# Two relational graph convolution layers followed by a graph attention layer

A Trainium2 kernel in raw Bass, and a series of changes to it. Each change is traced through the code, then its result is given.

The asserts fix the sizes: 25 node tiles of 128 rows, `GROUPS` = 104 groups of four edge chunks, `EC` = 400 edge columns and `YC` = 4 product pieces per tile. PE transposes tiles, multiplies them by the relation and root weights, and builds a count histogram and an edge permutation by accumulating one-hot products in PSUM. ScalarE copies PSUM results out and scales one-hot lanes, VectorE normalises, counts and places edges and adds summed rows into their tiles, Pool copies tiles to PE's feed and gathers rows by indirect DMA, and SP loads inputs and stores rows. Each engine runs its own program over rings of slots, and only semaphore counts such as `y_prod`, `root_out`, `hist_ready` and `perm_hi` order one engine against another.

## The inputs

The reference program's inputs, by name, type and shape:

~~~text
x: float32 [3125, 256]
src: int32 [50000]
dst: int32 [50000]
edge_type_8: int32 [50000]
L0_gnn_W1: float32 [8, 256, 256]
L0_gnn_Wroot1: float32 [256, 256]
L0_gnn_b1: float32 [256]
L0_gnn_W2: float32 [8, 256, 256]
L0_gnn_Wroot2: float32 [256, 256]
L0_gnn_b2: float32 [256]
L1_gnn_W: float32 [256, 64]
L1_gnn_Wl: float32 [4, 64]
L1_gnn_Wr: float32 [4, 64]
L1_gnn_b: float32 [64]
~~~

## The kernel

This version passes the check below. Parts that the changes do not touch are left out, as marked.

~~~python
from contextlib import ExitStack
import numpy as np
import concourse.bass as bass
from concourse import mybir
F32 = mybir.dt.float32
F16 = mybir.dt.float16
I32 = mybir.dt.int32
U8 = mybir.dt.uint8
ALU = mybir.AluOpType
ACT = mybir.ActivationFunctionType
PE = mybir.EngineType.PE
DVE = mybir.EngineType.DVE
P = 128
SHIFT = 7
def build_gnn(nc, x, src, dst, etype, W1, Wroot1, b1, W2, Wroot2, b2, Wg, Wl, Wr, bg, out):
    N, D = x.shape
    E = src.shape[0]
    R = W1.shape[0]
    OD, HEADS = Wg.shape[1], Wl.shape[0]
    TILES = -(-N // P)
    TAIL = N - (TILES - 1) * P
    KH = D // P
    EP = next(p for p in range(P, 0, -1) if E % p == 0)
    EC = E // EP
    CHUNKS = -(-(E // P + TILES) // 16) * 16
    GROUPS = CHUNKS // 4
    TURNS = GROUPS // 4
    PLAIN_TURNS = 2
    assert TILES % 5 == 0 and TILES == GROUPS // 4 - 1 and GROUPS % 8 == 0 and EC % 16 == 0
    assert CHUNKS >= EC and CHUNKS >= E // P + TILES and CHUNKS <= 512
    assert KH == 2 and HEADS * OD == D
    YC = R * D // 512
    BESIDE = {PLAIN_TURNS: ("hist", 2, 0), PLAIN_TURNS + 1: ("hist", 3, 2 * 5 * YC),
              PLAIN_TURNS + 2: ("perm", 3, 0)}
    PERM_BESIDE = 3 * 5 * YC
    assert PLAIN_TURNS + 3 == TILES // 5 and 5 * 5 * YC == EC // 4 and PERM_BESIDE % 4 == 0
    HC = TILES * R
    TW = OD + HEADS
    AW = D + HEADS
    EPS_LN, EPS_ROW, SLOPE = 1e-5, 1e-12, 0.2
    y_dram = nc.dram_tensor("y_rows", (TILES * P * R, D), F32, kind="Internal").ap()
    tab_dram = nc.dram_tensor("attention_rows", (TILES * P, TW), F32, kind="Internal").ap()
    y_tiles = y_dram.rearrange("(t p r) d -> p t (r d)", p=P, r=R)
    tab_tiles = tab_dram.rearrange("(t p) c -> p t c", p=P)
    with ExitStack() as ctx:
        def sb(name, shape, dt):
            return ctx.enter_context(nc.sbuf_tensor(name, shape, dt))
        def sem(name):
            return ctx.enter_context(nc.semaphore(name))
        bank = [ctx.enter_context(nc.psum_tensor(f"bank{i}", [P, 512], F32)) for i in range(6)]
        turn16 = [ctx.enter_context(nc.psum_tensor(f"turn16_{i}", [P, 1024], F16)) for i in range(2)]
        root_ps, turn_ps, count_ps, hist_ps = bank[2:6]
        perm_ps = [t[:, :].bitcast(F32) for t in turn16]
        iota16 = sb("iota16", [P, 512], F16)
        iota4 = sb("iota4", [P, P, 4], F16)
# ... lines 56 to 163 left out
        def at_least(eng, s, value):
            if not (isinstance(value, int) and value <= 0):
                eng.wait_ge(s, value)
        def turns(eng, step, lag, count=GROUPS, ring=4, peel=0):
            first = peel or (2 if lag >= 2 else 1)
            for i in range(first):
                for q in range(ring):
                    step(i, q)
            with eng.Fori(first, count // ring) as i:
                for q in range(ring):
                    step(i, q)
            for q in range(lag):
                step(count // ring, q)
        def item(i, q, lag, count=GROUPS, ring=4):
            i2, q2 = i + (q - lag) // ring, (q - lag) % ring
            there = not isinstance(i, int) or 0 <= ring * i2 + q2 < count
            return there, ring * i2 + q2, i2, q2
        def tile_ids(engine, o, g):
            _, ids = nc.values_load_multi_w_load_instructions(
                o.tid[0:1, bass.ds(4 * g, 4)], engines=[engine], min_val=0, max_val=TILES - 1,
                skip_runtime_bounds_check_because="the ids are clamped to TILES - 1 when they are made")
            return ids
        def node_tile(t, width=D):
            return bass.ds(t * width, width)
        def block_numbers(q, n, blocks, first):
            at = first + (q * YC + n) * blocks
            return range(at, at + blocks)
        block = ctx.enter_context(nc.Block())
        @block.sync
        def _(sp):
            sp.dma_start(dst_i[:, :], dst.rearrange("(p c) -> p c", p=EP)).then_inc(e_in, 16)
            sp.dma_start(src_i[:, :], src.rearrange("(p c) -> p c", p=EP)).then_inc(e_in, 16)
            sp.dma_start(et_i[:, :], etype.rearrange("(p c) -> p c", p=EP)).then_inc(e_in, 16)
            sp.wait_ge(const_done, 1)
            sp.dma_start(xb[:, 0:(TILES - 1) * D].rearrange("p (t d) -> p t d", d=D),
                         x[0:(TILES - 1) * P, :].rearrange("(t p) d -> p t d", p=P)).then_inc(x_in, 16)
            sp.dma_start(xb[0:TAIL, (TILES - 1) * D:], x[(TILES - 1) * P:, :]).then_inc(x_in, 16)
            def load_weights(W, Wroot, done):
                for k in range(KH):
                    sp.dma_start(w_sb[:, k, :].rearrange("p (r e) -> p r e", r=R),
                                 W[:, k * P:(k + 1) * P, :].rearrange("r p e -> p r e")).then_inc(done, 16)
                sp.dma_start(wroot_sb[:, :, :], Wroot.rearrange("(k p) e -> p k e", p=P)).then_inc(done, 16)
            load_weights(W1, Wroot1, w1_in)
            sp.dma_start(bias1[:, :], b1.unsqueeze(0).broadcast_to([P, D])).then_inc(b_in, 16)
            sp.dma_start(bias2[:, :], b2.unsqueeze(0).broadcast_to([P, D])).then_inc(b_in, 16)
            sp.dma_start(biasg[:, :], bg.unsqueeze(0).broadcast_to([P, OD])).then_inc(b_in, 16)
            sp.dma_start(wg_sb[:, :, :], Wg.rearrange("(k p) e -> p k e", p=P)).then_inc(wg_in, 16)
            with nc.allow_non_contiguous_dma(reason="two 64 x 4 matrices, turned"):
                sp.dma_start(head_w[:, OD:OD + HEADS], Wr.rearrange("h o -> o h")).then_inc(wg_in, 16)
                sp.dma_start(head_w[:, OD + HEADS:], Wl.rearrange("h o -> o h")).then_inc(wg_in, 16)
            def store_y(layer):
                with sp.Fori(0, TILES) as t:
                    for n in range(YC):
                        sp.wait_ge(y_out, (t + layer * TILES) * YC + n + 1)
                        sp.dma_start(y_tiles[:, bass.ds(t, 1), n * 512:(n + 1) * 512],
                                     ystage[:, n:n + 1, :]).then_inc(y_stored[n], 16)
            store_y(0)
            sp.wait_ge(root_prod, TILES)
            load_weights(W2, Wroot2, w2_in)
            sp.wait_ge(added1, CHUNKS)
            store_y(1)
            for n in range(5):
                sp.wait_ge(tab_out, (n + 1) * TILES // 5)
                part = slice(n * TILES // 5, (n + 1) * TILES // 5)
                sp.dma_start(tab_tiles[:, part, :], tabst[:, part, :]).then_inc(tab_stored, 16)
            for t in range(0, TILES, 5):
                sp.wait_ge(out_done, t // 5 + 1)
                last = t + 5 >= TILES
                full = TILES - 1 - t if last else 5
                sp.dma_start(out[t * P:(t + full) * P, :].rearrange("(t p) d -> p t d", p=P),
                             xb[:, t * D:(t + full) * D].rearrange("p (t d) -> p t d", d=D)).then_inc(out_stored, 16)
                if last:
                    sp.dma_start(out[(TILES - 1) * P:, :], xb[0:TAIL, (TILES - 1) * D:]).then_inc(out_stored, 16)
            sp.wait_ge(out_stored, 16 * (-(-TILES // 5) + 1))
        @block.gpsimd
        def _(pool):
            pool.iota(iota16[:, :], [[1, 512]], base=0, channel_multiplier=0,
                      allow_small_or_imprecise_dtypes=True).then_inc(pool_const, 1)
            pool.iota(iota4[:, :, :], [[1, P], [0, 4]], base=0, channel_multiplier=0,
                      allow_small_or_imprecise_dtypes=True).then_inc(pool_const, 1)
            pool.iota(lane_no[:, :], [[1, 1]], base=0, channel_multiplier=1,
                      allow_small_or_imprecise_dtypes=True).then_inc(pool_const, 1)
            def feed_tiles(phase):
                def step(i, q):
                    t = 5 * i + q
                    if phase != 1:
                        pool.wait_ge(normed, t + 1 + phase // 2 * TILES)
                    at_least(pool, turned, t - 4 + phase * TILES)
                    pool.tensor_copy(feed[:, q, :], acc[:, node_tile(t)]).then_inc(fed, 1)
                turns(pool, step, 0, TILES, 5)
            def gather(layer, o, table, ring, used):
                def place(q, g):
                    pool.tensor_copy(idx_ring[:, 4 * q:4 * q + 4], o.idx[:, bass.ds(4 * g, 4)]).then_inc(idx_placed, 1)
                def step(i, q):
                    g = 8 * i + q
                    at_least(pool, used, g - 3)
                    pool.wait_ge(idx_placed, g + 1 + layer * (GROUPS + 1))
                    pool.sem_inc(pool_passed, 1)
                    for u in range(4):
                        if u == 2:
                            place((q + 1) % 8, g + 1)
                        s = 4 * (q % 4) + u
                        pool.indirect_dma_start(
                            out=ring[:, s, :], out_offset=None, in_=table,
                            in_offset=bass.IndirectOffsetOnAxis(ap=idx_ring[:, 4 * q + u:4 * q + u + 1], axis=0),
                        ).then_inc(landed[s], 16)
                place(0, 0)
                turns(pool, step, 0, GROUPS, 8)
            feed_tiles(0)
            pool.wait_ge(order_done, 1)
            for n in range(YC):
                pool.wait_ge(y_stored[n], 16 * TILES)
            gather(0, by_dst, y_dram, rows, summed1)
            pool.wait_ge(added1, CHUNKS)
            feed_tiles(1)
            for n in range(YC):
                pool.wait_ge(y_stored[n], 32 * TILES)
            gather(1, by_dst, y_dram, rows, summed2)
            feed_tiles(2)
            pool.wait_ge(order_done, 2)
            pool.wait_ge(tab_stored, 80)
            gather(2, by_src, tab_dram, arows, rhs_done)
            for n in range(5):
                pool.wait_ge(plus_done, n + 1)
                xs = xb[:, 5 * n * D:5 * (n + 1) * D]
                pool.tensor_tensor(xs, xs, expo[:, (n % 2) * 5 * D:(n % 2 + 1) * 5 * D], ALU.add).then_inc(out_done, 1)
        @block.tensor
        def _(pe):
            def turn_tile(i, q, phase):
                there, t, _, tq = item(i, q, 0, TILES, 5)
                if there:
                    pe.wait_ge(fed, t + 1 + phase * TILES)
                    at_least(pe, hT_done, t + phase * TILES)
                    for k in range(KH):
                        last = pe.transpose(turn_ps[:, k * P:(k + 1) * P], feed[:, tq, k * P:(k + 1) * P], ident[:, :])
                    last.then_inc(turned, 1)
            def product_tile(i, q, layer, beside=None):
                there, t, _, tq = item(i, q, 1, TILES, 5)
                if there:
                    pe.wait_ge(hT_done, t + 1 + layer * TILES)
                    for n in range(YC):
                        at_least(pe, y_out, (t + layer * TILES) * YC + n - 1)
                        for k in range(KH):
                            last = pe.matmul(bank[n % 2][:, :], hT[:, tq, k * P:(k + 1) * P],
                                             w_sb[:, k, n * 512:(n + 1) * 512], start=(k == 0), stop=(k == KH - 1))
                        last.then_inc(y_prod, 1)
                        if beside:
                            beside(n)
                    at_least(pe, root_out, t + layer * TILES)
                    for k in range(KH):
                        last = pe.matmul(root_ps[:, 0:D], hT[:, tq, k * P:(k + 1) * P], wroot_sb[:, k, :],
                                         start=(k == 0), stop=(k == KH - 1))
                    last.then_inc(root_prod, 1)
            def histogram(c4, b):
                pe.wait_ge(hist_ready, c4 + 1)
                for u in range(4):
                    last = pe.matmul(hist_ps[:, 0:HC], lanes[:, b, :, u], wide[:, 4 * b + u, 0:HC],
                                     start=False, stop=False, skip_group_check=True)
                last.then_inc(hist_used, 1)
            def permute(c4, b):
                pe.wait_ge(perm_ready, c4 + 1)
                pe.wait_ge(perm_hi, c4 + 1)
                for u in range(4):
                    pe.matmul(perm_ps[0][:, 0:CHUNKS], lanes_hi[:, b, :, u], wide[:, 4 * b + u, :],
                              start=False, stop=False, skip_group_check=True)
                    last = pe.matmul(perm_ps[1][:, 0:CHUNKS], lanes_lo[:, b, :, u], wide[:, 4 * b + u, :],
                                     start=False, stop=False, skip_group_check=True)
                last.then_inc(perm_used, 1)
            def open_sum(ps, width):
                pe.matmul(ps[:, 0:width], zeros16[:, 0:P], zeros16[:, 0:width], start=True, stop=False,
                          skip_group_check=True)
            def sum_counts(n):
                pe.wait_ge(counts_ready, n + 1)
                at_least(pe, counts_read, n)
                pe.matmul(count_ps[:, 0:TILES], ones[0:EP, :], n_in[:, :], start=True, stop=True)
                pe.matmul(count_ps[:, TILES:2 * TILES], before[0:EP, :], n_in[:, :],
                          start=True, stop=True).then_inc(counts_summed, 1)
            pe.wait_ge(const_done, 1)
            sum_counts(0)
            pe.wait_ge(w1_in, 16 * (KH + 1))
            def layer1(i, q):
                turn_tile(i, q, 0)
                product_tile(i, q, 0)
            for q in range(5):
                layer1(0, q)
            with pe.Fori(1, PLAIN_TURNS) as i:
                for q in range(5):
                    layer1(i, q)
            for i, (kind, blocks, first) in BESIDE.items():
                if first == 0:
                    if kind == "hist":
                        open_sum(hist_ps, HC)
                    else:
                        open_sum(perm_ps[0], CHUNKS)
                        open_sum(perm_ps[1], CHUNKS)
                def beside(q, n):
                    for c4 in block_numbers(q, n, blocks, first):
                        (histogram if kind == "hist" else permute)(c4, c4 % 4)
                for q in range(5):
                    turn_tile(i, q, 0)
                    product_tile(i, q, 0, lambda n: beside(q, n))
            layer1(TILES // 5, 0)
            with pe.Fori(PERM_BESIDE // 4, GROUPS // 4) as i:
                for b in range(4):
                    permute(4 * i + b, b)
            pe.wait_ge(rcnt_done, 1)
            pe.wait_ge(order_done, 1)
            def turn_hot(g, gq, ready, read_out, done):
                pe.wait_ge(ready, g + 1)
                at_least(pe, read_out, g - 1)
                for u in range(4):
                    last = pe.transpose(turn16[gq % 2][:, u * P:(u + 1) * P], hot16[:, 4 * gq + u, :], ident16[:, :])
                last.then_inc(done, 1)
            def look_up(g, gq, ids, table, width, ready, used, done):
                pe.wait_ge(ready, g + 1)
                at_least(pe, used, g - 1)
                for u in range(4):
                    last = pe.matmul(bank[4 + gq % 2][:, u * width:(u + 1) * width],
                                     hotT[:, gq % 2, u * P:(u + 1) * P], table[:, node_tile(ids[u], width)],
                                     start=True, stop=True)
                last.then_inc(done, 1)
            def sum_rows(g, gi, gq, layer, ready, added, done):
                pe.wait_ge(ready, g + 1)
                at_least(pe, added, 4 * (g - 1))
                for u in range(4):
                    s = 4 * gq + u
                    pe.wait_ge(landed[s], 16 * (gi + 1 + layer * TURNS))
                    last = pe.matmul(bank[2 * (gq % 2) + u // 2][:, (u % 2) * D:(u % 2 + 1) * D],
                                     hot[:, s, :], rows[:, s, :], start=True, stop=True)
                last.then_inc(done, 1)
            def step1(i, q):
                there, g, _, gq = item(i, q, 0)
                if there:
                    turn_hot(g, gq, hot_ready, hotT_done, turnT)
                there, g, _, gq = item(i, q, 1)
                if there:
                    look_up(g, gq, tile_ids(PE, by_dst, g), rcnt, R, hotT_done, picked, looked)
                there, g, gi, gq = item(i, q, 3)
                if there:
                    sum_rows(g, gi, gq, 0, hot_w, added1, summed1)
            turns(pe, step1, 3)
            pe.wait_ge(w2_in, 16 * (KH + 1))
            def layer2(i, q):
                turn_tile(i, q, 1)
                product_tile(i, q, 1)
# ... lines 409 to 417 left out
            def step2(i, q):
                there, g, gi, gq = item(i, q, 1)
                if there:
                    sum_rows(g, gi, gq, 1, hot2, added2, summed2)
                    permute(g + GROUPS, gq)
# ... lines 423 to 443 left out
            def step3(i, q):
# ... lines 445 to 454 left out
                if there:
                    look_up(g, gq, tile_ids(PE, by_src, g), el_tab, HEADS, hotT3, z_done, looked3)
                there, g, _, gq = item(i, q, 0)
                if there:
                    turn_hot(g, gq, hot3, hotT3, turnT3)
            turns(pe, step3, 4)
        @block.scalar
        def _(act):
            def square_roots(n):
                act.wait_ge(stats_done, n + 1)
                act.activation(rstd[:, :], mv[:, :, 1], ACT.Sqrt, bias=eps_col[:, 0:1]).then_inc(sqrt_done, 1)
            def turned_out(i, q, phase):
                there, t, _, tq = item(i, q, 0, TILES, 5)
                if there:
                    act.wait_ge(turned, t + 1 + phase * TILES)
                    if phase < 2:
                        at_least(act, root_prod, t - 4 + phase * TILES)
                    else:
                        at_least(act, x1_prod, t - 4)
                    act.activation(hT[:, tq, :], turn_ps[:, 0:D], ACT.Relu).then_inc(hT_done, 1)
            def pieces_out(i, q, layer, beside=None):
                there, t, _, tq = item(i, q, 1, TILES, 5)
                if there:
                    for n in range(YC):
                        if beside:
                            beside(n)
                        act.wait_ge(y_prod, (t + layer * TILES) * YC + n + 1)
                        at_least(act, y_stored[n], 16 * (t + layer * TILES))
                        act.activation(ystage[:, n, :], bank[n % 2][:, :], ACT.Copy).then_inc(y_out, 1)
                    act.wait_ge(root_prod, t + 1 + layer * TILES)
                    act.activation(acc[:, node_tile(t)], root_ps[:, 0:D], ACT.Copy).then_inc(root_out, 1)
            def high_lanes(g, b, o, before_):
                act.wait_ge(perm_lane, g + before_ + 1)
                for u in range(4):
                    last = act.activation(lanes_hi[:, b, :, u], lanes[:, b, :, u], ACT.Copy,
                                          scale=o.hi[:, bass.ds(4 * g + u, 1)])
                last.then_inc(perm_hi, 1)
            act.wait_ge(const_done, 1)
            square_roots(0)
            def layer1(i, q):
                turned_out(i, q, 0)
                pieces_out(i, q, 0)
            for q in range(5):
                layer1(0, q)
            with act.Fori(1, PLAIN_TURNS + 2) as i:
                for q in range(5):
                    layer1(i, q)
            _, blocks, first = BESIDE[PLAIN_TURNS + 2]
            def beside(q, n):
                for c4 in block_numbers(q, n, blocks, first):
                    high_lanes(c4, c4 % 4, by_dst, 0)
            for q in range(5):
                turned_out(PLAIN_TURNS + 2, q, 0)
                pieces_out(PLAIN_TURNS + 2, q, 0, lambda n: beside(q, n))
            layer1(TILES // 5, 0)
            with act.Fori(PERM_BESIDE // 4, GROUPS // 4) as i:
                for b in range(4):
                    high_lanes(4 * i + b, b, by_dst, 0)
            def hot_turned(g, gq, turned_, used):
                act.wait_ge(turned_, g + 1)
                at_least(act, used, g - 1)
                return act.activation(hotT[:, gq % 2, :], turn16[gq % 2][:, 0:512], ACT.Copy)
            def step1(i, q):
                there, g, _, gq = item(i, q, 0)
                if there:
                    hot_turned(g, gq, turnT, looked).then_inc(hotT_done, 1)
                there, g, _, gq = item(i, q, 2)
                if there:
                    act.wait_ge(picked, g + 1)
                    at_least(act, summed1, g - 3)
                    for u in range(4):
                        last = act.activation(hot[:, 4 * gq + u, :], hot16[:, 4 * gq + u, :], ACT.Copy,
                                              scale=weight[:, bass.ds(4 * g + u, 1)])
                    last.then_inc(hot_w, 1)
            turns(act, step1, 2)
            def layer2(i, q):
                turned_out(i, q, 1)
                pieces_out(i, q, 1)
            turns(act, layer2, 1, TILES, 5)
            turns(act, lambda i, q: high_lanes(4 * i + q, q, by_src, GROUPS), 0)
            square_roots(1)
            def table_rows(i, q):
                turned_out(i, q, 2)
                there, t, _, tq = item(i, q, 1, TILES, 5)
                if there:
                    act.wait_ge(x1_prod, t + 1)
                    at_least(act, tab_prod, t - 4)
                    act.activation(x1T[:, tq, :], bank[0][0:OD, 0:P], ACT.Copy).then_inc(x1_out, 1)
            turns(act, table_rows, 1, TILES, 5, 2)
            def step3(i, q):
                there, g, _, gq = item(i, q, 2)
                if there:
                    act.wait_ge(z_done, g + 1)
                    at_least(act, summed3, 4 * (g - 3))
                    act.activation(arhs[:, 4 * gq:4 * gq + 4, D:AW], zbuf[:, gq, :, :], ACT.Exp).then_inc(e_done, 1)
                    act.activation(hot[:, 4 * gq:4 * gq + 4, :], hot16[:, 4 * gq:4 * gq + 4, :],
                                   ACT.Copy).then_inc(hot3_w, 1)
                there, g, _, gq = item(i, q, 0)
                if there:
                    hot_turned(g, gq, turnT3, looked3).then_inc(hotT3, 1)
            turns(act, step3, 2)
            for n in range(5):
# ... lines 557 to 563 left out
                act.wait_ge(below, 2 * n + 2)
                act.activation(e5, e5, ACT.Copy, bias=-1.0).then_inc(exp_done, 1)
        @block.vector
        def _(dve):
            linked = [0]
            def link(ins):
                linked[0] += 1
                ins.then_inc(dve_link, 1)
                dve.wait_ge(dve_link, linked[0])
            def norm_tiles(n):
                with dve.Fori(0, TILES) as t:
                    dve.bn_stats(stats[:, bass.ds(t, 1), :].rearrange("p a b -> p (a b)"), xb[:, node_tile(t)])
                link(dve.drain())
                for t in range(TILES):
                    dve.bn_aggr(mv[:, t, :], stats[:, t, :])
                link(dve.drain())
                dve.nop().then_inc(stats_done, 1)
                dve.wait_ge(sqrt_done, n + 1)
                link(dve.reciprocal(rstd[:, :], rstd[:, :]))
                with dve.Fori(0, TILES) as t:
                    dve.tensor_scalar(acc[:, node_tile(t)], xb[:, node_tile(t)],
                                      mv[:, bass.ds(t, 1), 0:1].rearrange("p a b -> p (a b)"),
                                      rstd[:, bass.ds(t, 1)], ALU.subtract, ALU.mult).then_inc(normed, 1)
            real = slice(0, EC)
            def conv_row():
                link(dve.scalar_tensor_tensor(out=tmp_i[:, real], in0=src_i[:, :], scalar=float(R), in1=et_i[:, :],
                                              op0=ALU.mult, op1=ALU.add))
                return tmp_i[:, real]
            def count(n, o, key, payload):
                link(dve.tensor_scalar(tmp_i[:, real], key, SHIFT, None, ALU.arith_shift_right))
                link(dve.tensor_copy(tile_f[:, real], tmp_i[:, real]))
                at_least(dve, counts_summed, n)
                for k in range(TILES):
                    dve.tensor_scalar(o.member[:, k, :], tile_f[:, :], float(k), None, ALU.is_equal, ALU.add,
                                      accum_out=n_in[:, k:k + 1])
                link(dve.drain())
                dve.nop().then_inc(counts_ready, 1)
                link(dve.tensor_scalar(low_i[:, real], key, P - 1, None, ALU.bitwise_and))
                if n == 0:
                    link(dve.tensor_copy(low16[:, real], low_i[:, real]))
                    link(dve.scalar_tensor_tensor(out=tile_rel[:, real], in0=tile_f[:, real], scalar=float(R),
                                                  in1=et_i[:, :], op0=ALU.mult, op1=ALU.add))
                row = payload()
                link(dve.tensor_scalar(tmp2_i[:, real], row, 4, None, ALU.arith_shift_right))
                link(dve.tensor_copy(o.hi[:, real], tmp2_i[:, real]))
                link(dve.tensor_scalar(tmp2_i[:, real], row, 15, None, ALU.bitwise_and))
                link(dve.scalar_tensor_tensor(out=pos[:, real], in0=tmp2_i[:, real], scalar=float(P),
                                              in1=low_i[:, real], op0=ALU.mult, op1=ALU.add))
                link(dve.tensor_scalar(o.lo[:, real], pos[:, real], 1.0, None, ALU.add))
            def place(n, o):
                dve.wait_ge(counts_summed, n + 1)
                link(dve.tensor_scalar(tot_i[:, :], count_ps[:, 0:TILES], float(P - 1), None, ALU.add))
                link(dve.tensor_scalar(tot_i[:, :], tot_i[:, :], SHIFT, None, ALU.arith_shift_right))
                link(dve.tensor_copy(nch[:, :], tot_i[:, :]))
                link(dve.tensor_tensor_scan(cend[:, :], nch[:, :], zeros16[:, 0:TILES], 0.0, ALU.add, ALU.add))
                link(dve.tensor_tensor(start[:, :], cend[:, :], nch[:, :], ALU.subtract))
                link(dve.scalar_tensor_tensor(out=start[:, :], in0=start[:, :], scalar=float(P),
                                              in1=count_ps[:, TILES:2 * TILES], op0=ALU.mult, op1=ALU.add))
                dve.nop().then_inc(counts_read, 1)
                link(dve.tensor_scalar(start[:, :], start[:, :], -1.0, None, ALU.add))
                link(dve.memset(pos[:, :], -1.0))
                link(dve.memset(tid_f[:, :], 0.0))
                for k in range(TILES):
                    link(dve.tensor_tensor_scan(run[:, k % 2, :], o.member[:, k, :], zeros16[0:EP, :],
                                                start[0:EP, k:k + 1], ALU.add, ALU.add))
                    link(dve.copy_predicated(pos[:, :], o.member[:, k, :], run[:, k % 2, :]))
                    link(dve.scalar_tensor_tensor(out=tid_f[:, :], in0=iota16[0:1, 0:CHUNKS], scalar=cend[0:1, k:k + 1],
                                                  in1=tid_f[:, :], op0=ALU.is_ge, op1=ALU.add))
                link(dve.tensor_scalar(o.tid[:, :], tid_f[:, :], float(TILES - 1), None, ALU.min))
                link(dve.tensor_copy(tmp_i[:, :], pos[:, :]))
                link(dve.tensor_scalar(tmp2_i[:, :], tmp_i[:, :], SHIFT, None, ALU.arith_shift_right))
                link(dve.tensor_copy(o.chunk[:, :], tmp2_i[:, :]))
                link(dve.tensor_scalar(tmp2_i[:, :], tmp_i[:, :], P - 1, None, ALU.bitwise_and))
                link(dve.tensor_copy(o.lane[:, :], tmp2_i[:, :]))
            def four(columns, g):
                return columns[:, bass.ds(4 * g, 4)].unsqueeze(1).broadcast_to([EP, P, 4])
            def columns(g, b, o, before_):
                at_least(dve, perm_used, g + before_ - 3)
                dve.tensor_tensor(lanes[:, b, :, :], iota4[0:EP, :, :], four(o.lane, g),
                                  ALU.is_equal).then_inc(perm_lane, 1)
                for u in range(4):
                    dve.tensor_scalar(wide[:, 4 * b + u, :], iota16[0:EP, 0:CHUNKS], o.chunk[:, bass.ds(4 * g + u, 1)],
                                      None, ALU.is_equal)
                dve.wait_ge(perm_lane, g + before_ + 1)
                dve.tensor_tensor(lanes_lo[:, b, :, :], lanes[:, b, :, :], four(o.lo, g),
                                  ALU.mult).then_inc(perm_ready, 1)
            def finish_order(o, n):
                dve.wait_ge(perm_used, GROUPS * (n + 1))
                hi, lo = perm_ps[0][:, 0:CHUNKS], perm_ps[1][:, 0:CHUNKS]
                link(dve.tensor_scalar(slot_i[:, :], lo, -1.0, 0.0, ALU.add, ALU.max))
# ... lines 654 to 658 left out
                link(dve.scalar_tensor_tensor(out=o.loc[:, :], in0=empty[:, :], scalar=-float(P), in1=slot2_i[:, :],
                                              op0=ALU.mult, op1=ALU.add))
                if n == 0:
                    link(dve.tensor_scalar(slot2_i[:, :], o.idx[:, 0:CHUNKS], R - 1, None, ALU.bitwise_and))
                    link(dve.tensor_copy(et_f[:, :], slot2_i[:, :]))
                dve.nop().then_inc(order_done, 1)
            link(dve.memset(zeros16[:, :], 0.0))
            link(dve.memset(xb[:, (TILES - 1) * D:], 0.0))
            link(dve.memset(eps_col[:, :], EPS_LN))
            link(dve.memset(ones[:, :], 1.0))
# ... lines 669 to 671 left out
                link(dve.memset(o.lo[:, :], 0.0))
                link(dve.memset(o.idx[:, CHUNKS:], 0))
            dve.wait_ge(pool_const, 3)
            link(dve.tensor_scalar(ident[:, :], iota16[:, 0:P], lane_no[:, 0:1], None, ALU.is_equal))
            link(dve.tensor_scalar(ident16[:, :], iota16[:, 0:P], lane_no[:, 0:1], None, ALU.is_equal))
            link(dve.tensor_scalar(before[:, :], iota16[:, 0:P], lane_no[:, 0:1], None, ALU.is_gt))
            link(dve.tensor_scalar(head_w[:, 0:OD], iota16[0:OD, 0:OD], lane_no[0:OD, 0:1], None, ALU.is_equal))
            dve.nop().then_inc(const_done, 1)
            dve.wait_ge(e_in, 48)
            count(0, by_dst, dst_i[:, :], conv_row)
            dve.wait_ge(x_in, 32)
            norm_tiles(0)
            place(0, by_dst)
            dve.wait_ge(b_in, 48)
            def hist_block(i, b):
                g = 4 * i + b
                at_least(dve, hist_used, g - 3)
                dve.tensor_tensor(lanes[:, b, :, :], iota4[0:EP, :, :], four(low16, g), ALU.is_equal)
                for u in range(4):
                    last = dve.tensor_scalar(wide[:, 4 * b + u, 0:HC], iota16[0:EP, 0:HC],
                                             tile_rel[:, bass.ds(4 * g + u, 1)], None, ALU.is_equal)
                last.then_inc(hist_ready, 1)
            turns(dve, hist_block, 0, EC // 4, 4)
            def permute_dst(i, q):
                columns(4 * i + q, q, by_dst, 0)
                if q == 3 and not isinstance(i, int):
                    dve.wait_ge(root_out, i)
                    at_tile = acc[:, node_tile(i - 1)]
                    dve.tensor_tensor(at_tile, at_tile, bias1[:, :], ALU.add)
            dve.wait_ge(hist_used, EC // 4)
            turns(dve, permute_dst, 0)
            link(dve.tensor_scalar(rcnt[:, :], hist_ps[:, 0:HC], 1.0, None, ALU.max))
            link(dve.reciprocal(rcnt[:, :], rcnt[:, :]))
            dve.nop().then_inc(rcnt_done, 1)
            finish_order(by_dst, 0)
            def add_sum(g, u, ids, source, added, target, width):
                at_least(dve, added, 4 * g + u)
                to = target[:, node_tile(ids[u], width)]
                dve.tensor_tensor(to, source, to, ALU.add).then_inc(added, 1)
            def conv_sum(gq, u):
                return bank[2 * (gq % 2) + u // 2][:, (u % 2) * D:(u % 2 + 1) * D]
            def step1(i, q):
                there, g, _, gq = item(i, q, 0)
                if there:
                    at_least(dve, hot_w, g - 3)
                    for u in range(4):
                        last = dve.tensor_scalar(hot16[:, 4 * gq + u, :], iota16[:, 0:P],
                                                 by_dst.loc[:, bass.ds(4 * g + u, 1)], None, ALU.is_equal)
                    last.then_inc(hot_ready, 1)
                there, g, _, gq = item(i, q, 2)
# ... lines 722 to 725 left out
                        last = dve.scalar_tensor_tensor(out=trash[:, u, :], in0=iota16[:, 0:R],
                                                        scalar=et_f[:, bass.ds(4 * g + u, 1)],
                                                        in1=bank[4 + gq % 2][:, u * R:(u + 1) * R], op0=ALU.is_equal,
                                                        op1=ALU.mult, accum_out=weight[:, bass.ds(4 * g + u, 1)])
                    last.then_inc(picked, 1)
                there, g, _, gq = item(i, q, 4)
                if there:
                    ids = tile_ids(DVE, by_dst, g)
                    dve.wait_ge(summed1, g + 1)
                    for u in range(4):
                        add_sum(g, u, ids, conv_sum(gq, u), added1, acc, D)
            turns(dve, step1, 4)
            dve.wait_ge(added1, CHUNKS)
            count(1, by_src, src_i[:, :], lambda: dst_i[:, :])
            place(1, by_src)
            with dve.Fori(0, TILES) as t:
                dve.tensor_tensor(xb[:, node_tile(t)], xb[:, node_tile(t)], bias2[:, :], ALU.add)
            link(dve.drain())
            def root2(i, q):
                t = 5 * i + q
                dve.wait_ge(root_out, t + 1 + TILES)
                dve.tensor_tensor(xb[:, node_tile(t)], acc[:, node_tile(t)], xb[:, node_tile(t)], ALU.add)
            turns(dve, root2, 0, TILES, 5)
            link(dve.drain())
            def step2(i, q):
                here, g, _, gq = item(i, q, 0)
                there2, g2, _, gq2 = item(i, q, 2)
                if there2:
                    ids = tile_ids(DVE, by_dst, g2)
                if here:
                    at_least(dve, summed2, g - 3)
                if there2:
                    dve.wait_ge(summed2, g2 + 1)
                for u in range(4):
                    if here:
                        last = dve.tensor_scalar(hot[:, 4 * gq + u, :], iota16[:, 0:P],
                                                 by_dst.loc[:, bass.ds(4 * g + u, 1)],
                                                 weight[:, bass.ds(4 * g + u, 1)], ALU.is_equal, ALU.mult)
                        if u == 3:
                            last.then_inc(hot2, 1)
                    if there2:
                        add_sum(g2, u, ids, conv_sum(gq2, u), added2, xb, D)
                if here:
                    columns(g, gq, by_src, GROUPS)
            turns(dve, step2, 2)
            dve.wait_ge(added2, CHUNKS)
            norm_tiles(1)
            finish_order(by_src, 1)
            def table_rows(i, q):
                t = 5 * i + q
                dve.wait_ge(tab_prod, t + 1)
                dve.tensor_copy(tabst[:, bass.ds(t, 1), :].rearrange("p a c -> p (a c)"), bank[1][:, 0:TW])
                dve.tensor_copy(el_tab[:, node_tile(t, HEADS)], bank[1][:, TW:TW + HEADS]).then_inc(tab_out, 1)
            turns(dve, table_rows, 0, TILES, 5)
            dve.wait_ge(fed, 3 * TILES)
            link(dve.memset(acc[:, :], 0.0))
            def scores(g, gi, gq):
                for u in range(4):
                    dve.wait_ge(landed[4 * gq + u], 16 * (gi + 1 + 2 * TURNS))
                dve.wait_ge(looked3, g + 1)
                at_least(dve, e_done, g - 3)
                dve.tensor_tensor(zbuf[:, gq, :, :],
                                  bank[4 + gq % 2][:, 0:4 * HEADS].rearrange("p (u h) -> p u h", u=4),
                                  arows[:, 4 * gq:4 * gq + 4, OD:TW], ALU.add).then_inc(z_sum, 1)
                dve.wait_ge(z_sum, g + 1)
                zf = zbuf[:, gq, :, :].rearrange("p u h -> p (u h)")
                dve.scalar_tensor_tensor(out=zf, in0=zf, scalar=SLOPE, in1=zf, op0=ALU.mult,
                                         op1=ALU.max).then_inc(z_done, 1)
# ... lines 794 to 829 left out
            for n in range(6):
                if n < 5:
# ... lines 832 to 834 left out
                    dve.tensor_tensor(v, v, biasg[:, :].unsqueeze(1).unsqueeze(1).broadcast_to([P, 5, HEADS, OD]),
                                      ALU.add).then_inc(value_done, 1)
                if n:
                    dve.wait_ge(exp_done, n)
                    e5 = expo[:, ((n - 1) % 2) * 5 * D:((n - 1) % 2 + 1) * 5 * D].rearrange("p (t d) -> p t d", t=5)
                    v5 = av[:, 5 * n - 5:5 * n, 0:D]
                    dve.scalar_tensor_tensor(out=e5, in0=v5, scalar=0.0, in1=e5, op0=ALU.max,
                                             op1=ALU.add).then_inc(plus_done, 1)
_INS = ["x", "src", "dst", "edge_type_8", "L0_gnn_W1", "L0_gnn_Wroot1", "L0_gnn_b1", "L0_gnn_W2", "L0_gnn_Wroot2",
        "L0_gnn_b2", "L1_gnn_W", "L1_gnn_Wl", "L1_gnn_Wr", "L1_gnn_b"]
def kernel(**inputs):
# ... lines 846 to 849 left out
    for name in _INS:
        a = np.ascontiguousarray(inputs[name])
        arrays[f"in_{name}"] = a
        args.append(nc.dram_tensor(f"in_{name}", a.shape, mybir.dt.from_np(a.dtype), kind="ExternalInput").ap())
    shape = inputs["x"].shape
    args.append(nc.dram_tensor("out_0", shape, F32, kind="ExternalOutput").ap())
# ... lines 856 to 859 left out
~~~

## The check

Each version is built for the chip and then run in the instruction-level simulator with its race detector on. The run must end, and the outputs must be finite and agree with the reference within bounds. A version can fail by a data race (a PSUM bank conflict among them), a semaphore race, a deadlock, NaN or inf, wrong values, a read of memory that it has not written, or a refusal by the build. The simulator fills memory that was never written with NaN and refuses most reads of bytes that still belong to an earlier tile.

## Change 1, to the kernel above

~~~diff
--- before.py
+++ after.py
@@ -26,14 +26,14 @@
     GROUPS = CHUNKS // 4
     TURNS = GROUPS // 4
     PLAIN_TURNS = 2
+    FULL_TURNS = TILES // 5 - 1
     assert TILES % 5 == 0 and TILES == GROUPS // 4 - 1 and GROUPS % 8 == 0 and EC % 16 == 0
+    HIST_LAST = [8, 8, EC // 4 - (FULL_TURNS - PLAIN_TURNS) * 40 - 16, 0, 0]
+    PERM_LAST = [0, 0, 4, 8, 8]
+    assert HIST_LAST[2] > 0 and sum(PERM_LAST) % 4 == 0 and PERM_LAST.count(0) == 2
     assert CHUNKS >= EC and CHUNKS >= E // P + TILES and CHUNKS <= 512
     assert KH == 2 and HEADS * OD == D
     YC = R * D // 512
-    BESIDE = {PLAIN_TURNS: ("hist", 2, 0), PLAIN_TURNS + 1: ("hist", 3, 2 * 5 * YC),
-              PLAIN_TURNS + 2: ("perm", 3, 0)}
-    PERM_BESIDE = 3 * 5 * YC
-    assert PLAIN_TURNS + 3 == TILES // 5 and 5 * 5 * YC == EC // 4 and PERM_BESIDE % 4 == 0
     HC = TILES * R
     TW = OD + HEADS
     AW = D + HEADS
@@ -185,9 +185,6 @@
             return ids
         def node_tile(t, width=D):
             return bass.ds(t * width, width)
-        def block_numbers(q, n, blocks, first):
-            at = first + (q * YC + n) * blocks
-            return range(at, at + blocks)
         block = ctx.enter_context(nc.Block())
         @block.sync
         def _(sp):
@@ -297,7 +294,7 @@
                     for k in range(KH):
                         last = pe.transpose(turn_ps[:, k * P:(k + 1) * P], feed[:, tq, k * P:(k + 1) * P], ident[:, :])
                     last.then_inc(turned, 1)
-            def product_tile(i, q, layer, beside=None):
+            def product_tile(i, q, layer):
                 there, t, _, tq = item(i, q, 1, TILES, 5)
                 if there:
                     pe.wait_ge(hT_done, t + 1 + layer * TILES)
@@ -307,8 +304,6 @@
                             last = pe.matmul(bank[n % 2][:, :], hT[:, tq, k * P:(k + 1) * P],
                                              w_sb[:, k, n * 512:(n + 1) * 512], start=(k == 0), stop=(k == KH - 1))
                         last.then_inc(y_prod, 1)
-                        if beside:
-                            beside(n)
                     at_least(pe, root_out, t + layer * TILES)
                     for k in range(KH):
                         last = pe.matmul(root_ps[:, 0:D], hT[:, tq, k * P:(k + 1) * P], wroot_sb[:, k, :],
@@ -349,21 +344,24 @@
             with pe.Fori(1, PLAIN_TURNS) as i:
                 for q in range(5):
                     layer1(i, q)
-            for i, (kind, blocks, first) in BESIDE.items():
-                if first == 0:
-                    if kind == "hist":
-                        open_sum(hist_ps, HC)
-                    else:
-                        open_sum(perm_ps[0], CHUNKS)
-                        open_sum(perm_ps[1], CHUNKS)
-                def beside(q, n):
-                    for c4 in block_numbers(q, n, blocks, first):
-                        (histogram if kind == "hist" else permute)(c4, c4 % 4)
+            open_sum(hist_ps, HC)
+            with pe.Fori(PLAIN_TURNS, FULL_TURNS) as i:
                 for q in range(5):
-                    turn_tile(i, q, 0)
-                    product_tile(i, q, 0, lambda n: beside(q, n))
+                    layer1(i, q)
+                    for k in range(8):
+                        histogram((i - PLAIN_TURNS) * 40 + q * 8 + k, (q * 8 + k) % 4)
+            open_sum(perm_ps[0], CHUNKS)
+            open_sum(perm_ps[1], CHUNKS)
+            for q in range(5):
+                layer1(FULL_TURNS, q)
+                for k in range(HIST_LAST[q]):
+                    c4 = (FULL_TURNS - PLAIN_TURNS) * 40 + sum(HIST_LAST[:q]) + k
+                    histogram(c4, c4 % 4)
+                for k in range(PERM_LAST[q]):
+                    c4 = sum(PERM_LAST[:q]) + k
+                    permute(c4, c4 % 4)
             layer1(TILES // 5, 0)
-            with pe.Fori(PERM_BESIDE // 4, GROUPS // 4) as i:
+            with pe.Fori(sum(PERM_LAST) // 4, GROUPS // 4) as i:
                 for b in range(4):
                     permute(4 * i + b, b)
             pe.wait_ge(rcnt_done, 1)
@@ -472,12 +470,10 @@
                     else:
                         at_least(act, x1_prod, t - 4)
                     act.activation(hT[:, tq, :], turn_ps[:, 0:D], ACT.Relu).then_inc(hT_done, 1)
-            def pieces_out(i, q, layer, beside=None):
+            def pieces_out(i, q, layer):
                 there, t, _, tq = item(i, q, 1, TILES, 5)
                 if there:
                     for n in range(YC):
-                        if beside:
-                            beside(n)
                         act.wait_ge(y_prod, (t + layer * TILES) * YC + n + 1)
                         at_least(act, y_stored[n], 16 * (t + layer * TILES))
                         act.activation(ystage[:, n, :], bank[n % 2][:, :], ACT.Copy).then_inc(y_out, 1)
@@ -496,18 +492,16 @@
                 pieces_out(i, q, 0)
             for q in range(5):
                 layer1(0, q)
-            with act.Fori(1, PLAIN_TURNS + 2) as i:
+            with act.Fori(1, FULL_TURNS) as i:
                 for q in range(5):
                     layer1(i, q)
-            _, blocks, first = BESIDE[PLAIN_TURNS + 2]
-            def beside(q, n):
-                for c4 in block_numbers(q, n, blocks, first):
+            for q in range(5):
+                layer1(FULL_TURNS, q)
+                for k in range(PERM_LAST[q]):
+                    c4 = sum(PERM_LAST[:q]) + k
                     high_lanes(c4, c4 % 4, by_dst, 0)
-            for q in range(5):
-                turned_out(PLAIN_TURNS + 2, q, 0)
-                pieces_out(PLAIN_TURNS + 2, q, 0, lambda n: beside(q, n))
             layer1(TILES // 5, 0)
-            with act.Fori(PERM_BESIDE // 4, GROUPS // 4) as i:
+            with act.Fori(sum(PERM_LAST) // 4, GROUPS // 4) as i:
                 for b in range(4):
                     high_lanes(4 * i + b, b, by_dst, 0)
             def hot_turned(g, gq, turned_, used):
~~~

The change drops `BESIDE` and interleaves `histogram` and `permute` blocks per tile inside `pe.Fori` turns and one unrolled turn, with `high_lanes` on ScalarE placed after `layer1` to match. Two things are to be checked: whether `HIST_LAST` and `PERM_LAST` with the loops cover every block once in order, and whether each `permute` wait on `perm_hi` is met by a `high_lanes` that needs no later PE work.

`EC` is 400, so VectorE makes 100 histogram blocks, and `GROUPS` is 104. `HIST_LAST` is [8, 8, 4, 0, 0] and `PERM_LAST` sums to 20. On PE, turns 2 and 3 issue 2 × 5 × 8 = 80 histograms; the unrolled turn 4 issues 80 to 99, then permutes 0 to 19. `pe.Fori(sum(PERM_LAST) // 4, GROUPS // 4)` runs 5 to 25 and issues 20 to 103. Every block comes once, in order.

Permute 0 stands on PE behind `layer1(4, 2)` and histogram 99. ScalarE's `layer1(4, 2)` needs `turned` 23, `y_prod` 88 and `root_prod` 22, all raised by PE's own `layer1(4, 2)`. It then runs `high_lanes` 0 to 3, which await `perm_lane` from `columns`. VectorE starts those at `hist_used` 100, given by histogram 99, and up to block 19 `permute_dst` asks for `root_out` 4 or less.

Steps q = 3 and q = 4 also put PE's `layer1` before their permutes. Blocks 20 to 103 follow `layer1(5, 0)` on both engines, so no `perm_hi` wait leads back to later PE work.

Verdict: it passes the check.

Result: the version passed the check.

## Change 2, on top of change 1

~~~diff
--- before.py
+++ after.py
@@ -490,20 +490,8 @@
             def layer1(i, q):
                 turned_out(i, q, 0)
                 pieces_out(i, q, 0)
-            for q in range(5):
-                layer1(0, q)
-            with act.Fori(1, FULL_TURNS) as i:
-                for q in range(5):
-                    layer1(i, q)
-            for q in range(5):
-                layer1(FULL_TURNS, q)
-                for k in range(PERM_LAST[q]):
-                    c4 = sum(PERM_LAST[:q]) + k
-                    high_lanes(c4, c4 % 4, by_dst, 0)
-            layer1(TILES // 5, 0)
-            with act.Fori(sum(PERM_LAST) // 4, GROUPS // 4) as i:
-                for b in range(4):
-                    high_lanes(4 * i + b, b, by_dst, 0)
+            turns(act, layer1, 1, TILES, 5)
+            turns(act, lambda i, q: high_lanes(4 * i + q, q, by_dst, 0), 0)
             def hot_turned(g, gq, turned_, used):
                 act.wait_ge(turned_, g + 1)
                 at_least(act, used, g - 1)
~~~

The change replaces ScalarE's split layer-1 loops with one `turns` call over all tiles, followed by one `turns` call over all `high_lanes` blocks. Two things are to be checked: whether the `perm_hi` counts that `permute` awaits in turn `FULL_TURNS` arrive without ScalarE needing PE work queued behind that `permute`, and whether the two `turns` calls cover the same tiles and blocks once, in order.

After `layer1(4, 2)` on both engines, `turned` is 23. PE then issues histograms 96 to 99 and, because `PERM_LAST[2]` is 4, permute 0. Histogram 99 brings `hist_used` to 100, so VectorE runs its first `columns` and `perm_ready` reaches 1. The second wait of `permute` asks for `perm_hi` 1.

The first `high_lanes` now stands behind all layer-1 steps on ScalarE. Its next step is `layer1(4, 3)`, where `act.wait_ge(turned, t + 1 + phase * TILES)` with t = 23 asks for 24. That increment belongs to PE's `turn_tile(4, 3)`, behind permute 0. PE waits at `perm_hi` 0 of 1 and ScalarE at `turned` 23 of 24. The Trainium skill's TensorE page says that matmuls start in program order and that ScalarE's queue is strict FIFO, so neither passes its wait.

As to coverage, the first `turns` call runs turns 0 to 4 and then `step(5, 0)`, which gives tiles 0 to 24 once. The second runs 26 × 4 = 104 blocks. The sets are complete; their order on ScalarE closes the circle.

Verdict: it deadlocks.

Result: the version deadlocked.

~~~text
DeadlockException: Deadlock detected!
simulate(): machine quiescent with 21 timeline(s) still parked — deadlock:
  Core 0: PE waits for ACT, ACT waits for PE.
  The program has branches, so an instruction said to be still to come may never run.
  Core 0: PE is stuck at I-2299 (Matmult, kernel.py:322): perm_hi (Sem131) is 0 and must be >= 1. ACT I-5067 (Activation, kernel.py:485) would add 1, but comes 47 instructions after I-4975, where ACT is stuck; 15 more instructions would add to it.
  Core 0: ACT is stuck at I-4975 (RegisterAlu, just before k
~~~

## Change 3, to the kernel above

~~~diff
--- before.py
+++ after.py
@@ -681,7 +681,9 @@
             count(0, by_dst, dst_i[:, :], conv_row)
             dve.wait_ge(x_in, 32)
             norm_tiles(0)
+            count(1, by_src, src_i[:, :], lambda: dst_i[:, :])
             place(0, by_dst)
+            place(1, by_src)
             dve.wait_ge(b_in, 48)
             def hist_block(i, b):
                 g = 4 * i + b
@@ -691,15 +693,13 @@
                     last = dve.tensor_scalar(wide[:, 4 * b + u, 0:HC], iota16[0:EP, 0:HC],
                                              tile_rel[:, bass.ds(4 * g + u, 1)], None, ALU.is_equal)
                 last.then_inc(hist_ready, 1)
+                if b == 3:
+                    dve.wait_ge(root_out, i + 1)
+                    at_tile = acc[:, node_tile(i)]
+                    dve.tensor_tensor(at_tile, at_tile, bias1[:, :], ALU.add)
             turns(dve, hist_block, 0, EC // 4, 4)
-            def permute_dst(i, q):
-                columns(4 * i + q, q, by_dst, 0)
-                if q == 3 and not isinstance(i, int):
-                    dve.wait_ge(root_out, i)
-                    at_tile = acc[:, node_tile(i - 1)]
-                    dve.tensor_tensor(at_tile, at_tile, bias1[:, :], ALU.add)
             dve.wait_ge(hist_used, EC // 4)
-            turns(dve, permute_dst, 0)
+            turns(dve, lambda i, q: columns(4 * i + q, q, by_dst, 0), 0)
             link(dve.tensor_scalar(rcnt[:, :], hist_ps[:, 0:HC], 1.0, None, ALU.max))
             link(dve.reciprocal(rcnt[:, :], rcnt[:, :]))
             dve.nop().then_inc(rcnt_done, 1)
~~~

The change adds `count(1, ...)` and `place(1, by_src)` ahead of the histogram and moves the `bias1` additions from `permute_dst` into `hist_block`. Two things are to be checked: whether PE reaches `sum_counts(1)` without needing anything VectorE issues after `place(1, by_src)`, and whether `root_out` reaches `i + 1` at each `hist_block` wait without PE first needing a later `hist_ready`.

From its start to turn 2, PE runs `sum_counts(0)`, turns 0 and 1 of `layer1`, then piece 0 of tile 9 with `beside(0)`. `counts_summed` is therefore 1. In `place(1, by_src)`, `dve.wait_ge(counts_summed, n + 1)` asks for 2. Meanwhile `beside(0)` issues `histogram(0)`, which asks for `hist_ready` 1, and `hist_block` stands behind `place(1, by_src)` on VectorE. A second `sum_counts` could only come behind `histogram(0)` on PE. VectorE waits at `counts_summed` 1 of 2 for PE, and PE at `hist_ready` 0 of 1 for VectorE. With PE stopped, ScalarE, Pool and SP run out of tiles too.

The wait at `b == 3` asks for `root_out` 17 after block 67, before block 68 is made. In turn 3, q = 2, n = 1 takes blocks 40 + 9 × 3 = 67 to 69. They lie beside piece 1 of tile 16, whose root product follows all four pieces, so only 16 root products exist at that point. This is a second circle, but it lies in turn 3, and PE already stops in turn 2.

Verdict: it deadlocks.

Result: the version deadlocked.

~~~text
DeadlockException: Deadlock detected!
simulate(): machine quiescent with 46 timeline(s) still parked — deadlock:
  core 0 I-11490: parked on SemWait { wait: SyncWait { sync_type: semaphore, id: 116, ant_name: Some("y_out"), wait_mode: sem_ge_reg, wait_value: None, wait_reg: Some("SP_tmp_82") }, receive_overhead_ns: 0 }
  core 0 I-11500: parked on SemWait { wait: SyncWait { sync_type: semaphore, id: 113, ant_name: Some("turned"), wait_mode: sem_ge_reg, wait_value: None, wait_reg: Some("Pool_tmp_216") }, receive_overhead_ns: 8 }
  core 0 I-1693: parked on DeviceAcquire { device: Engine { engine: PE, component: WAIT_STAGE }, role: OTHER, parts: DeviceParts { mask: 65535, mode: 0 } }
[cut]
~~~

## Change 4, to the kernel above

~~~diff
--- before.py
+++ after.py
@@ -481,8 +481,9 @@
                         act.wait_ge(y_prod, (t + layer * TILES) * YC + n + 1)
                         at_least(act, y_stored[n], 16 * (t + layer * TILES))
                         act.activation(ystage[:, n, :], bank[n % 2][:, :], ACT.Copy).then_inc(y_out, 1)
-                    act.wait_ge(root_prod, t + 1 + layer * TILES)
-                    act.activation(acc[:, node_tile(t)], root_ps[:, 0:D], ACT.Copy).then_inc(root_out, 1)
+                    if layer == 0:
+                        act.wait_ge(root_prod, t + 1)
+                        act.activation(acc[:, node_tile(t)], root_ps[:, 0:D], ACT.Copy).then_inc(root_out, 1)
             def high_lanes(g, b, o, before_):
                 act.wait_ge(perm_lane, g + before_ + 1)
                 for u in range(4):
@@ -494,22 +495,8 @@
             def layer1(i, q):
                 turned_out(i, q, 0)
                 pieces_out(i, q, 0)
-            for q in range(5):
-                layer1(0, q)
-            with act.Fori(1, PLAIN_TURNS + 2) as i:
-                for q in range(5):
-                    layer1(i, q)
-            _, blocks, first = BESIDE[PLAIN_TURNS + 2]
-            def beside(q, n):
-                for c4 in block_numbers(q, n, blocks, first):
-                    high_lanes(c4, c4 % 4, by_dst, 0)
-            for q in range(5):
-                turned_out(PLAIN_TURNS + 2, q, 0)
-                pieces_out(PLAIN_TURNS + 2, q, 0, lambda n: beside(q, n))
-            layer1(TILES // 5, 0)
-            with act.Fori(PERM_BESIDE // 4, GROUPS // 4) as i:
-                for b in range(4):
-                    high_lanes(4 * i + b, b, by_dst, 0)
+            turns(act, layer1, 1, TILES, 5)
+            turns(act, lambda i, q: high_lanes(4 * i + q, q, by_dst, 0), 0)
             def hot_turned(g, gq, turned_, used):
                 act.wait_ge(turned_, g + 1)
                 at_least(act, used, g - 1)
~~~

The change limits ScalarE's copy of `root_ps` into `acc` to layer 0 and runs all layer-1 tiles there before any `high_lanes` block. Two things are to be checked: whether the waits on `root_out` above `TILES` in `root2` and `product_tile` still have a producer, and whether `permute` beside the products gets `perm_hi` without ScalarE needing later PE work.

`root_out` is raised by ScalarE's copy of `root_ps` into `acc`, now under `if layer == 0:`, which gives 25 increments. In layer 2 `root2` asks for `t + 1 + TILES`, 26 at its first tile, and `product_tile` asks for 26 before the root product of tile 1. The layer-2 calls of `pieces_out`, which answered those waits, no longer raise the count. That is a fault, but all of it lies behind layer 1 on PE and VectorE.

In layer 1, PE's turn 4 starts with the transposes of tile 20 and the products of tile 19. Piece 0 brings `y_prod` to 19 × 4 + 1 = 77, and `beside(0)` then issues permute 0. All 100 histograms ran in turns 2 and 3, so VectorE's `columns` can raise `perm_ready`. Next, permute 0 asks for `perm_hi` 1.

On ScalarE the first `high_lanes` stands behind every step of `turns(act, layer1, 1, TILES, 5)`. In `layer1(4, 0)` it copies piece 0 and then asks for `y_prod` 78. Piece 1 stands behind permute 0 on PE. PE waits at `perm_hi` 0 of 1 and ScalarE at `y_prod` 77 of 78, for each other.

Verdict: it deadlocks.

Result: the version deadlocked.

~~~text
DeadlockException: Deadlock detected!
simulate(): machine quiescent with 21 timeline(s) still parked — deadlock:
  Core 0: PE waits for ACT, ACT waits for PE.
  The program has branches, so an instruction said to be still to come may never run.
  Core 0: PE is stuck at I-2396 (Matmult, kernel.py:327): perm_hi (Sem131) is 0 and must be >= 1. ACT I-5616 (Activation, kernel.py:490) would add 1, but comes 93 instructions after I-5420, where ACT is stuck; 15 more instructions would add to it.
  Core 0: ACT is stuck at I-5420 (EventSemaphore, just befor
~~~

## Change 5, on top of change 1

~~~diff
--- before.py
+++ after.py
@@ -25,12 +25,9 @@
     CHUNKS = -(-(E // P + TILES) // 16) * 16
     GROUPS = CHUNKS // 4
     TURNS = GROUPS // 4
-    PLAIN_TURNS = 2
-    FULL_TURNS = TILES // 5 - 1
-    assert TILES % 5 == 0 and TILES == GROUPS // 4 - 1 and GROUPS % 8 == 0 and EC % 16 == 0
-    HIST_LAST = [8, 8, EC // 4 - (FULL_TURNS - PLAIN_TURNS) * 40 - 16, 0, 0]
-    PERM_LAST = [0, 0, 4, 8, 8]
-    assert HIST_LAST[2] > 0 and sum(PERM_LAST) % 4 == 0 and PERM_LAST.count(0) == 2
+    PLAIN_TURNS = 3
+    HIST_IN_TURNS = (TILES // 5 - PLAIN_TURNS) * 40
+    assert TILES % 5 == 0 and GROUPS % 8 == 0 and EC % 16 == 0
     assert CHUNKS >= EC and CHUNKS >= E // P + TILES and CHUNKS <= 512
     assert KH == 2 and HEADS * OD == D
     YC = R * D // 512
@@ -341,27 +338,23 @@
                 product_tile(i, q, 0)
             for q in range(5):
                 layer1(0, q)
+            sum_counts(1)
             with pe.Fori(1, PLAIN_TURNS) as i:
                 for q in range(5):
                     layer1(i, q)
             open_sum(hist_ps, HC)
-            with pe.Fori(PLAIN_TURNS, FULL_TURNS) as i:
+            with pe.Fori(PLAIN_TURNS, TILES // 5) as i:
                 for q in range(5):
                     layer1(i, q)
                     for k in range(8):
                         histogram((i - PLAIN_TURNS) * 40 + q * 8 + k, (q * 8 + k) % 4)
+            layer1(TILES // 5, 0)
+            with pe.Fori(HIST_IN_TURNS // 4, EC // 16) as i:
+                for b in range(4):
+                    histogram(4 * i + b, b)
             open_sum(perm_ps[0], CHUNKS)
             open_sum(perm_ps[1], CHUNKS)
-            for q in range(5):
-                layer1(FULL_TURNS, q)
-                for k in range(HIST_LAST[q]):
-                    c4 = (FULL_TURNS - PLAIN_TURNS) * 40 + sum(HIST_LAST[:q]) + k
-                    histogram(c4, c4 % 4)
-                for k in range(PERM_LAST[q]):
-                    c4 = sum(PERM_LAST[:q]) + k
-                    permute(c4, c4 % 4)
-            layer1(TILES // 5, 0)
-            with pe.Fori(sum(PERM_LAST) // 4, GROUPS // 4) as i:
+            with pe.Fori(0, GROUPS // 4) as i:
                 for b in range(4):
                     permute(4 * i + b, b)
             pe.wait_ge(rcnt_done, 1)
@@ -477,8 +470,9 @@
                         act.wait_ge(y_prod, (t + layer * TILES) * YC + n + 1)
                         at_least(act, y_stored[n], 16 * (t + layer * TILES))
                         act.activation(ystage[:, n, :], bank[n % 2][:, :], ACT.Copy).then_inc(y_out, 1)
-                    act.wait_ge(root_prod, t + 1 + layer * TILES)
-                    act.activation(acc[:, node_tile(t)], root_ps[:, 0:D], ACT.Copy).then_inc(root_out, 1)
+                    if layer == 0:
+                        act.wait_ge(root_prod, t + 1)
+                        act.activation(acc[:, node_tile(t)], root_ps[:, 0:D], ACT.Copy).then_inc(root_out, 1)
             def high_lanes(g, b, o, before_):
                 act.wait_ge(perm_lane, g + before_ + 1)
                 for u in range(4):
@@ -490,20 +484,8 @@
             def layer1(i, q):
                 turned_out(i, q, 0)
                 pieces_out(i, q, 0)
-            for q in range(5):
-                layer1(0, q)
-            with act.Fori(1, FULL_TURNS) as i:
-                for q in range(5):
-                    layer1(i, q)
-            for q in range(5):
-                layer1(FULL_TURNS, q)
-                for k in range(PERM_LAST[q]):
-                    c4 = sum(PERM_LAST[:q]) + k
-                    high_lanes(c4, c4 % 4, by_dst, 0)
-            layer1(TILES // 5, 0)
-            with act.Fori(sum(PERM_LAST) // 4, GROUPS // 4) as i:
-                for b in range(4):
-                    high_lanes(4 * i + b, b, by_dst, 0)
+            turns(act, layer1, 1, TILES, 5)
+            turns(act, lambda i, q: high_lanes(4 * i + q, q, by_dst, 0), 0)
             def hot_turned(g, gq, turned_, used):
                 act.wait_ge(turned_, g + 1)
                 at_least(act, used, g - 1)
@@ -675,7 +657,9 @@
             count(0, by_dst, dst_i[:, :], conv_row)
             dve.wait_ge(x_in, 32)
             norm_tiles(0)
+            count(1, by_src, src_i[:, :], lambda: dst_i[:, :])
             place(0, by_dst)
+            place(1, by_src)
             dve.wait_ge(b_in, 48)
             def hist_block(i, b):
                 g = 4 * i + b
@@ -685,15 +669,13 @@
                     last = dve.tensor_scalar(wide[:, 4 * b + u, 0:HC], iota16[0:EP, 0:HC],
                                              tile_rel[:, bass.ds(4 * g + u, 1)], None, ALU.is_equal)
                 last.then_inc(hist_ready, 1)
+                if b == 3:
+                    dve.wait_ge(root_out, i + 1)
+                    at_tile = acc[:, node_tile(i)]
+                    dve.tensor_tensor(at_tile, at_tile, bias1[:, :], ALU.add)
             turns(dve, hist_block, 0, EC // 4, 4)
-            def permute_dst(i, q):
-                columns(4 * i + q, q, by_dst, 0)
-                if q == 3 and not isinstance(i, int):
-                    dve.wait_ge(root_out, i)
-                    at_tile = acc[:, node_tile(i - 1)]
-                    dve.tensor_tensor(at_tile, at_tile, bias1[:, :], ALU.add)
             dve.wait_ge(hist_used, EC // 4)
-            turns(dve, permute_dst, 0)
+            turns(dve, lambda i, q: columns(4 * i + q, q, by_dst, 0), 0)
             link(dve.tensor_scalar(rcnt[:, :], hist_ps[:, 0:HC], 1.0, None, ALU.max))
             link(dve.reciprocal(rcnt[:, :], rcnt[:, :]))
             dve.nop().then_inc(rcnt_done, 1)
@@ -729,18 +711,16 @@
                     for u in range(4):
                         add_sum(g, u, ids, conv_sum(gq, u), added1, acc, D)
             turns(dve, step1, 4)
-            dve.wait_ge(added1, CHUNKS)
-            count(1, by_src, src_i[:, :], lambda: dst_i[:, :])
-            place(1, by_src)
             with dve.Fori(0, TILES) as t:
                 dve.tensor_tensor(xb[:, node_tile(t)], xb[:, node_tile(t)], bias2[:, :], ALU.add)
             link(dve.drain())
             def root2(i, q):
                 t = 5 * i + q
-                dve.wait_ge(root_out, t + 1 + TILES)
-                dve.tensor_tensor(xb[:, node_tile(t)], acc[:, node_tile(t)], xb[:, node_tile(t)], ALU.add)
+                dve.wait_ge(root_prod, t + 1 + TILES)
+                dve.tensor_tensor(xb[:, node_tile(t)], root_ps[:, 0:D], xb[:, node_tile(t)],
+                                  ALU.add).then_inc(root_out, 1)
             turns(dve, root2, 0, TILES, 5)
-            link(dve.drain())
+            dve.wait_ge(root_out, 2 * TILES)
             def step2(i, q):
                 here, g, _, gq = item(i, q, 0)
                 there2, g2, _, gq2 = item(i, q, 2)
~~~

The change moves source-order counting and placing ahead of the histogram, reschedules `histogram`, `permute`, `high_lanes` and the `bias1` additions, and has `root2` read `root_ps` directly. Two things are to be checked: whether PE issues `sum_counts(1)` and enough root products before needing the `hist_ready` counts behind them, and whether `root_ps` is rewritten in layer 2 only after `root2` raises `root_out`.

`count(1, ...)` needs only `counts_summed` 1 and raises `counts_ready` to 2; `place(0, by_dst)` raises `counts_read` to 1. `sum_counts(1)` asks for these two and stands after PE's turn 0, before any histogram, so `place(1, by_src)` gets its 2. Through the wait at `b == 3`, block c needs `root_out` c // 4. After `layer1(i, q)`, 5i + q root products exist. The tightest step of each turn is q = 4: 9 needed against 19 in turn 3, and 19 against 24 in turn 4. Blocks 80 to 99 and all permutes follow `layer1(5, 0)`, as `high_lanes` follows ScalarE's layer 1.

Layer 1 leaves `root_out` at 25. In layer 2 `if layer == 0:` keeps ScalarE off `root_ps`. `root2` waits for `root_prod` t + 26, reads the bank and raises `root_out` to t + 26; the Trainium skill's PSUM page states that such an attached increment fires on completion. `product_tile` awaits t + 25 before writing tile t, so tile t - 1 has been read. The wait for 50 holds `hot2`, hence the next `sum_rows`, behind the last read.

Verdict: it passes the check.

Result: the version passed the check.
